# A change to a kernel

A Trainium2 kernel in raw Bass. Each change is traced through the code before it is run; then its result is given, and at the end why.

## The inputs

The reference program's inputs, by name, type and shape:

~~~text
L0_attn_x: float32 [2, 1024, 128]
L0_attn_Wq: float32 [128, 128]
L0_attn_Wk: float32 [128, 128]
L0_attn_Wv: float32 [128, 128]
L0_attn_Wbeta: float32 [128, 32]
L0_attn_bbeta: float32 [32]
L0_attn_Wo: float32 [128, 128]
L0_attn_bo: float32 [128]
L0_attn_ln_gamma: float32 [128]
L0_attn_ln_beta: float32 [128]
L0_ffn_router_w: float32 [8, 128]
L0_ffn_w1: float32 [8, 128, 512]
L0_ffn_w2: float32 [8, 512, 128]
L0_c: float32 [2, 128]
L0_wmod: float32 [128, 768]
~~~

## The kernel

This version passes the check below. Parts that the changes do not touch are left out, as marked.

~~~python
import numpy as np
import concourse.bass as bass
from concourse import mybir
from contextlib import ExitStack
F32 = mybir.dt.float32
BF16 = mybir.dt.bfloat16
U32 = mybir.dt.uint32
ALU = mybir.AluOpType
ACT = mybir.ActivationFunctionType
AX = mybir.AxisListType
P = 128
B, S, DM = 2, 1024, 128
# ... lines 13 to 15 left out
NE, FF = 8, 512
TOPK = 2
# ... lines 18 to 22 left out
LOGIT_MAX = float(np.log(0.999 / 0.001))
TG = 4
GPB = S // (TG * P)
GROUPS = B * GPB
# ... lines 27 to 52 left out
_widths = [("ident", P), ("gk", NSUB * P), ("own", P), ("cq", P), ("ck", P), ("kbias", NSUB),
           ("qbias", NSUB), ("later", P), ("hmask", HG), ("smask", SW), ("tri", P), ("spread", P), ("tile_half", TG * 2 * BPT), ("blk", BPT),
           ("cos", GROUPS * TG * ROPE_HALF), ("sin", GROUPS * TG * ROPE_HALF), ("keep", GROUPS), ("iota", NE), ("pid", GROUPS * TG * TOPK), ("to_token", GROUPS * TG * TOPK),
# ... lines 56 to 63 left out
def constants():
# ... lines 65 to 94 left out
    g, at = np.divmod(np.arange(GROUPS * TG * TOPK), TG * TOPK)
    c[:, COL["pid"]] = (g * P + r) * TG * TOPK + at
    c[:, COL["to_token"]] = PAIRS + (g * P + r) * TG + at // TOPK - c[:, COL["pid"]]
# ... lines 98 to 101 left out
class Event:
    def __init__(self, sem, per, ahead):
        self.sem, self.per, self.ahead = sem, per, per if ahead else 0
    def now(self, step, k=None):
        return step * self.per + (self.ahead + (self.per if k is None else k))
    def before(self, step, k=None):
        assert self.ahead
        return step * self.per + (self.per if k is None else k)
class Part:
    def __init__(self, g, step, lo, hi, banks):
        self.g, self.step, self.lo, self.hi = g, step, lo, hi
        self.n = hi - lo
        self.tiles = range(lo, hi)
        self.T_y, self.T_o, self.T_n, self.T_l, self.T_h = banks
        self.stats = 2 * (2 * lo + 1) if lo else 0
def program(nc, x_d, wall_d, wo_d, rows_d, rwt_d, w1_d, w2_d, ct_d, wmod_d, const_d, bo_d, out_d):
# ... lines 118 to 128 left out
    with ctx:
        def sb(name, shape, dt=F32):
            return ctx.enter_context(nc.sbuf_tensor(name, shape, dt))
        def sem(name):
            return ctx.enter_context(nc.semaphore(name))
        ahead_of = {"dve": [], "act": [], "pe": [], "pool": [], "sp": []}
        def event(name, per, ahead=None):
            e = Event(sem(name), per, ahead)
            if ahead:
                ahead_of[ahead].append(e)
            return e
# ... lines 140 to 201 left out
        fq = sb("fq", [P, TG * HC, NSUB])
        m1 = carve(TG, 2 * H, ROPE_HALF)
        m2 = carve(TG, 2 * H, ROPE_HALF)
        m3 = carve(TG, 2 * H, ROPE_HALF)
        m4 = carve(TG, 2 * H, ROPE_HALF)
        rot = carve(TG, 2 * H, DH)
        rexp = carve(TG, 2 * H, DH)
        phi = carve(TG, 2 * H, DH)
        qi = carve(TG, H, C, DH)
        ks = carve(TG, H, C, DH)
        v1 = sb("v1", [P, 2, TG, H, E1])
        vx = carve(2, TG, BPT, H * E1)
        qx = carve(TG, BPT, HG, BLK)
        fqx = carve(TG, BPT, HG, BLK)
        kT = sb("kT", [P, GT])
        fkT = sb("fkT", [P, GT])
        qiT = sb("qiT", [P, 2, GT])
        state = carve(NB, 2, PW)
        sbd = carve(2, BPT, 2, SW)
        s_sb = sb("s_sb", [P, 2, NHG, P])
        wts = sb("wts", [P, 2, H, BLK])
        den = sb("den", [P, TG, H])
        rden = sb("rden", [P, TG, H])
        y = sb("y", [P, TG, H, DH])
        yT = sb("yT", [P, GT])
        z3 = sb("z3", [P, TG, DM])
        n2 = sb("n2", [P, TG, DM])
# ... lines 229 to 235 stand in the diff
        oh = sb("oh", [P, TG, TOPK, NE])
        msk = sb("msk", [P, TG, NE], BF16)
        pre = sb("pre", [P, GROUPS + 2, NE], BF16)
        group_count = sb("group_count", [P, NE])
        rm = sb("rm", [P, TG, TOPK, NE])
        rk = sb("rk", [P, TG, TOPK])
        ov = sb("ov", [P, TG, TOPK])
        sl = sb("sl", [P, TG, TOPK])
        idx = sb("idx", [P, GROUPS, TG, TOPK], U32)
        shifted = sb("shifted", [P, TG, TOPK])
        dl = sb("dl", [P, TG])
        de = sb("de", [P, TG])
        dp = sb("dp", [P, TG])
        carve = carver()
        w1t = sb("w1t", [P, 2, FF])
        w2t = sb("w2t", [P, 2, FT, DM])
        xb = carve(2, CT, RW)
        lastx = sb("lastx", [NE, RW])
        last_p = sb("last_p", [P, 2, DM])
        ones_col = sb("ones_col", [P, 1])
        lastT = sb("lastT", [P, NE + 1])
        lastO = sb("lastO", [P, NE])
        lastR = sb("lastR", [NE, 2, DM])
        bT = carve(2, CAP)
        hid = carve(2, FT, CAP)
        meta = sb("meta", [P, 2, CT, 2])
        orow = carve(2, CT, DM)
# ... lines 263 to 274 left out
        ps = ctx.enter_context(nc.psum_tensor("ps", [P, 8, 512], F32))
        S_ps = ps[:, 0:NHG, 0:P]
        D_ps = ps[:, 0:NHG, P:2 * P]
        T0 = ps[:, 0, :]
        T4 = ps[:, 4, :]
        T5 = ps[:, 5, :]
        T6 = ps[:, 6, :]
        T7 = ps[:, 7, :]
        O_ps = ps[:, 6, 0:H * E1]
        Z_ps = ps[:, 4, 0:TG * HC]
        T7_top = ps[:, 7, 256:512]
        U_ps = ps[:, 7, 0:2 * BPT * PW].rearrange("p (a j w) -> p a j w", a=2, w=PW)
# ... lines 287 to 339 left out
        tk = event("k_T_ps", 1)
        tfk = event("fk_T_ps", 1)
        tqi = event("qi_T_ps", 2)
        qx_done = event("qx_done", 1)
        fqx_done = event("fqx_done", 1)
        kT_done = event("kT_done", 1)
        fkT_done = event("fkT_done", 1)
        qiT_done = event("qiT_done", 2)
        scored = event("heads_scored", TG, "pe")
        s_copied = event("s_copied", TG, "act")
        w_done = event("weights_done", TG, "dve")
        u_ps = event("u_ps", TG)
        st_done = event("state_done", 2 * NB, "dve")
        sbd_done = event("state_masked", TG)
        att_ps = event("attention_ps", TG, "pe")
        den_done = event("den_done", TG)
        rden_done = event("rden_done", TG)
        y_done = event("y_done", TG, "dve")
        yT_ps = event("yT_ps", 1)
        yT_done = event("yT_done", 1)
        o_ps = event("wo_ps", 1, "pe")
        z3_done = event("z3_done", TG)
        x2_done = event("x2_done", TG)
        n2_done = event("n2_done", TG)
        n2T = event("n2T_ps", 1)
        h2T_done = event("h2T_done", 1)
        h2_ps = event("h2_rows_ps", 1)
# ... lines 367 to 383 stand in the diff
        w2_in = [event(f"w2_in{u}", 16) for u in range(2)]
        xb_in = [event(f"xb_in{u}", 16) for u in range(2)]
        s_lastx, s_lastT, s_lastT_sb = sem("last_in"), sem("last_T"), sem("last_T_sb")
        bT_ps = [event(f"slots_T_ps{u}", 1) for u in range(2)]
        bT_done = [event(f"slots_T{u}", 3, "dve") for u in range(2)]
        meta_done = [event(f"slot_meta{u}", 1) for u in range(2)]
        up_ps = [event(f"up_ps{u}", 2 * FT, "pe") for u in range(2)]
        hid_done = [event(f"hidden{u}", 2 * FT, "act") for u in range(2)]
        r_ps = [event(f"rows_ps{u}", CT, "pe") for u in range(2)]
        last_done = [event(f"last_products{u}", FT, "dve") for u in range(2)]
        r_done = [event(f"rows_done{u}", CT + 1, "dve") for u in range(2)]
        osc = [event(f"rows_out{u}", 16 * CT) for u in range(2)]
        outs_left = [event(f"outs_left{u}", 1, "sp") for u in range(2)]
        s_lastO, s_lastR, s_lastS = sem("last_out_T"), sem("last_out_rows"), sem("last_rows_out")
        s_yb = [sem(f"pairs_in{g}") for g in range(GROUPS)]
        s_yt = [sem(f"tokens_in{g}") for g in range(GROUPS)]
        s_rowgate = sem("gates_of_last_expert")
        s_prep = sem("last_rows_prepared")
        s_ys, s_yo = sem("pairs_combined"), sem("out_ready")
        s_out = sem("out_written")
        def made(n, a):
            return 2 * (n - 1) + a + 1
        def whole(g):
            return Part(g, g, 0, TG, (T6, T7, T4, T7_top, ps[:, 3, :] if g < GROUPS - 2 else T4))
        half_a = Part(GROUPS - 1, GROUPS - 1, 0, TG // 2, (T4, T5, T4, T4, T5))
        half_b = Part(GROUPS - 1, GROUPS, TG // 2, TG, (T6, T7, T6, T6, T7))
        def rope_table(name, g, lo, hi):
# ... lines 411 to 414 left out
        def decay_banks(g):
            return (T4, T5) if g else (ps[:, 1, :], T0)
        def proj_bank(g, t):
            return ps[:, 5 - t % 2 if g else 4 + t % 2, :]
        def row_bank(u, a):
            return ps[:, 6 + (u * CT + a) % 2, :]
# ... lines 421 to 424 left out
        def id_table(name, p):
            return K[name].rearrange("p (g t k) -> p g t k", g=GROUPS, k=TOPK)[:, p.g, p.lo:p.hi]
        block = ctx.enter_context(nc.Block())
        def apart(eng):
            eng.sem_inc(s_apart, 1)
# ... lines 430 to 494 left out
        def _(pool):
# ... lines 496 to 502 left out
            def dispatch(p, lo, hi):
                if lo == p.lo * TOPK:
                    pool.wait_ge(s_filled, 16 * 18)
                    pool.wait_ge(row_done.sem, row_done.now(p.step))
                    pool.wait_ge(idx_done.sem, idx_done.now(p.step))
                    pool.wait_ge(wrow_done.sem, wrow_done.now(p.step))
                    pool.wait_ge(prow_done.sem, prow_done.now(p.step))
                apart(pool)
# ... lines 511 to 518 left out
            def residual_bias(g):
# ... lines 520 to 522 left out
                g_.tensor_tensor(x_, x_, group_table(attn_b, g), ALU.add).then_inc(xb_done.sem, 1)
            def keys_decayed(g):
                pool.wait_ge(phi_done.sem, phi_done.now(g))
                pool.wait_ge(ex_done.sem, ex_done.now(g))
                for t in range(TG):
                    f = ex[:, (2 * TG + t) * HC:(2 * TG + t + 1) * HC].rearrange("p (h c) -> p h c", c=C)
                    g_.tensor_tensor(ks[:, t], phi[:, t, H:2 * H, :].unsqueeze(2).to_broadcast([P, H, C, DH]),
                                     f.unsqueeze(3).to_broadcast([P, H, C, DH]), ALU.mult).then_inc(ks_done.sem, 1)
# ... lines 531 to 549 left out
            for p in (half_a, half_b):
                dispatch(p, p.lo * TOPK, p.hi * TOPK)
            def rows_out(u, i, lo, hi):
                for a in range(lo, hi):
                    pool.wait_ge(r_done[u].sem, r_done[u].now(i, rows_made(2 * i + u, a)))
                    apart(pool)
# ... lines 556 to 561 left out
            def last_rows_out(n):
                pool.wait_ge(s_prep, 3)
                pool.wait_ge(s_lastR, n + 1)
                apart(pool)
# ... lines 566 to 572 left out
        def _(act):
# ... lines 574 to 581 left out
            def inv_std(p, n):
# ... lines 583 to 585 left out
                act.wait_ge(log_done.sem, log_done.now(p.step, n + 1))
# ... lines 587 to 664 left out
            def output_T(p):
                act.wait_ge(yT_ps.sem, yT_ps.now(p.step))
                a_.copy(yT[:, p.lo * P:p.hi * P], p.T_y[:, p.lo * P:p.hi * P]).then_inc(yT_done.sem, 1)
            def second_input(p):
                act.wait_ge(n2T.sem, n2T.now(p.step))
                at = bass.ds(p.g, 1)
                a_.activation(h2T[:, p.lo * P:p.hi * P], p.T_n[:, p.lo * P:p.hi * P], ACT.Identity, bias=modc[:, 2, at], scale=modc[:, 3, at]).then_inc(h2T_done.sem, 1)
            def pair_rows(p):
                act.wait_ge(h2_ps.sem, h2_ps.now(p.step))
                for k in range(TOPK):
                    a_.copy(row[:, p.g, p.lo:p.hi, k, 0:DM], p.T_h.rearrange("p (t c) -> p t c", c=DM)[:, p.lo:p.hi]).then_inc(row_done.sem, 1)
            def gap(p):
                act.wait_ge(dl_done.sem, dl_done.now(p.step))
                a_.activation(de[:, p.lo:p.hi], dl[:, p.lo:p.hi], ACT.Exp).then_inc(de_done.sem, 1)
# ... lines 679 to 683 left out
            def act_body(g, more):
# ... lines 685 to 721 left out
                else:
                    output_T(half_a)
                    inv_std(half_a, 0)
                    inv_std(half_a, 1)
                    second_input(half_a)
                    output_T(half_b)
                    pair_rows(half_a)
                    gap(half_a)
                    inv_std(half_b, 0)
                    inv_std(half_b, 1)
                    second_input(half_b)
                    pair_rows(half_b)
                    gap(half_b)
# ... lines 735 to 764 left out
            for i in range(NE // 2):
                for u in range(2):
                    for k, (f, n) in enumerate(UPS):
# ... lines 768 to 772 left out
                        a_.activation(hid[:, u, f, c0:c0 + cn], ps[:, k % 4, 0:cn], ACT.Silu).then_inc(hid_done[u].sem, 1)
# ... lines 774 to 781 left out
        def _(dve):
# ... lines 783 to 794 left out
            def layernorm(src, at, done, first, lo=0, hi=TG, ready=None):
# ... lines 796 to 799 left out
                for t in range(lo, hi):
                    dve.wait_ge(done, first + (t - lo + 1))
                    apart(dve)
                    v_.bn_aggr(mv[:, at, t, :], st6[:, at, t, :]).then_inc(done, 1)
                dve.wait_ge(done, first + 2 * (hi - lo))
                v_.tensor_scalar(ve[:, at, lo:hi], mv[:, at, lo:hi, 1], LN_EPS, None, ALU.add).then_inc(done, 1)
# ... lines 806 to 810 left out
            def shifts(n, lo, hi):
                dve.wait_ge(s_rstd, n)
                v_.scalar_tensor_tensor(shift[:, lo:hi], mv[:, lo:hi, :, 0], -1.0, rstd[:, lo:hi], ALU.mult, ALU.mult).then_inc(s_shift, 1)
# ... lines 814 to 817 left out
            def rope_products(g, lo=0, hi=TG):
                dve.wait_ge(raw_done.sem, raw_done.now(g, hi))
                uv = raw[:, lo:hi, 0:2 * DM].rearrange("p t (h r d) -> p t h r d", r=2, d=ROPE_HALF)
                for n, (m_, r, name) in enumerate(((m1, 0, "cos"), (m2, 1, "sin"), (m3, 0, "sin"), (m4, 1, "cos"))):
                    v_.tensor_tensor(m_[:, lo:hi], uv[:, :, :, r, :], rope_table(name, g, lo, hi), ALU.mult).then_inc(rope_a.sem, hi - lo)
                    if n == 3 and hi == TG and g:
                        block_rates(g)
            def block_rates(g):
                dve.wait_ge(sum_ps.sem, sum_ps.now(g))
                v_.tensor_tensor(sums[:], decay_banks(g)[0][:, 448:448 + BPT].unsqueeze(1).to_broadcast([P, TG * 2, BPT]),
                                 K["tile_half"].rearrange("p (a b) -> p a b", b=BPT), ALU.mult).then_inc(sums_done.sem, 1)
            def rotated(g):
# ... lines 830 to 832 left out
                v_.scalar_tensor_tensor(rv[:, :, 0, :], flat(m1), 1.0, flat(m2), ALU.add, ALU.subtract).then_inc(rot_done.sem, 1)
                v_.scalar_tensor_tensor(rv[:, :, 1, :], flat(m3), 1.0, flat(m4), ALU.add, ALU.add).then_inc(rot_done.sem, 1)
# ... lines 835 to 838 left out
            def decayed_queries(g):
                dve.wait_ge(phi_done.sem, phi_done.now(g))
                dve.wait_ge(ex_done.sem, ex_done.now(g))
                for t in range(TG):
                    f = ex[:, (TG + t) * HC:(TG + t + 1) * HC].rearrange("p (h c) -> p h c", c=C)
                    v_.tensor_tensor(qi[:, t], phi[:, t, 0:H, :].unsqueeze(2).to_broadcast([P, H, C, DH]),
                                     f.unsqueeze(3).to_broadcast([P, H, C, DH]), ALU.mult).then_inc(qi_done.sem, 1)
            def queries_T(g):
# ... lines 847 to 849 left out
                for j in range(HG):
                    f = v_.tensor_scalar(qx[:, :, :, j, :].rearrange("p t b s -> p (t b) s"),
                                         T4.rearrange("p (n s) -> p n s", s=BLK), K["hmask"][:, j:j + 1], None, ALU.mult)
# ... lines 853 to 856 left out
            def states(g, t, first=False):
                dve.wait_ge(u_ps.sem, u_ps.now(g, t + 1))
                for j in range(BPT):
                    n = BPT * t + j
                    for a in range(2):
# ... lines 862 to 872 left out
                        v_.scalar_tensor_tensor(state[:, (n + 1) % NB, a, :], state[:, n, a, :], dec[:, g % 2, at:at + 1],
                                                U_ps[:, a, j, :], ALU.mult, ALU.add).then_inc(st_done.sem, 1)
            def mask_states(g, t):
# ... lines 876 to 881 left out
                v_.tensor_tensor(sbd[:, t % 2].rearrange("p j a (h w) -> p (j a) h w", w=PW),
                                 state[:, BPT * t:BPT * (t + 1)].rearrange("p j a w -> p (j a) w").unsqueeze(2).to_broadcast(pairs),
                                 K["smask"].rearrange("p (h w) -> p h w", w=PW).unsqueeze(1).to_broadcast(pairs), ALU.mult).then_inc(sbd_done.sem, 1)
            def gated(g, t):
# ... lines 886 to 890 left out
                v_.scalar_tensor_tensor(wts[:, t % 2].rearrange("p (a h) t -> p a (h t)", a=NHG), s_sb[:, t % 2], 0.0,
                                        D_ps, ALU.max, ALU.mult).then_inc(w_done.sem, 1)
            def normed(g, t):
                dve.wait_ge(att_ps.sem, att_ps.now(g, t + 1))
                ov_ = O_ps.rearrange("p (h e) -> p h e", e=E1)
                v_.tensor_scalar(den[:, t, :], ov_[:, :, DH], DEN_EPS, None, ALU.add).then_inc(den_done.sem, 1)
                dve.wait_ge(den_done.sem, den_done.now(g, t + 1))
                v_.reciprocal(rden[:, t, :], den[:, t, :]).then_inc(rden_done.sem, 1)
                dve.wait_ge(rden_done.sem, rden_done.now(g, t + 1))
                v_.tensor_tensor(y[:, t], ov_[:, :, 0:DH], rden[:, t, :].unsqueeze(2).to_broadcast([P, H, DH]), ALU.mult).then_inc(y_done.sem, 1)
            def own_norm(p):
                dve.wait_ge(o_ps.sem, o_ps.now(p.step))
                layernorm(p.T_o.rearrange("p (t c) -> p t c", c=DM), 0, stats_b.sem, stats_b.now(p.g, p.stats), p.lo, p.hi)
                ag = attn_g[:].rearrange("p b g c -> p (b g) c")[:, bass.ds(p.g, 1), :].rearrange("p a c -> p (a c)")
                for t in p.tiles:
                    v_.scalar_tensor_tensor(z3[:, t, :], p.T_o[:, t * P:(t + 1) * P], mv[:, 0, t, 0:1], ag, ALU.subtract, ALU.mult).then_inc(z3_done.sem, 1)
                dve.wait_ge(rstd_done.sem, rstd_done.now(p.step, 1))
                dve.wait_ge(xb_done.sem, xb_done.now(p.g))
                for t in p.tiles:
                    dve.wait_ge(z3_done.sem, z3_done.now(p.g, t + 1))
                    x_ = rows_of(X, p.g)[:, t, :]
                    v_.scalar_tensor_tensor(x_, z3[:, t, :], rstd[:, 0, t:t + 1], x_, ALU.mult, ALU.add).then_inc(x2_done.sem, 1)
            def second_statistics(p):
                layernorm(rows_of(X, p.g), 0, stats_b.sem, stats_b.now(p.g, p.stats + 2 * p.n + 1), p.lo, p.hi,
                          ready=lambda t: (x2_done.sem, x2_done.now(p.g, t + 1)))
            def second_norm(p):
                dve.wait_ge(rstd_done.sem, rstd_done.now(p.step, 2))
                for t in p.tiles:
                    v_.tensor_scalar(n2[:, t, :], rows_of(X, p.g)[:, t, :], mv[:, 0, t, 0:1], rstd[:, 0, t:t + 1], ALU.subtract, ALU.mult).then_inc(n2_done.sem, 1)
# ... lines 920 to 928 stand in the diff
                    dve.wait_ge(mx_done.sem, mx_done.now(p.g, t + 1))
                    apart(dve)
                    v_.max_index(ix[:, t, :], mx[:, t, :], lg[:, t, :]).then_inc(ix_done.sem, 1)
                v_.tensor_tensor(dl[:, at], mx[:, at, 1], mx[:, at, 0], ALU.subtract).then_inc(dl_done.sem, 1)
                dve.wait_ge(ix_done.sem, ix_done.now(p.g, p.hi))
                v_.tensor_copy(ef[:, at], ix[:, at, 0:TOPK]).then_inc(choice_steps.sem, 1)
                dve.wait_ge(choice_steps.sem, choice_steps.now(p.step, 1))
                v_.tensor_tensor(oh[:, at], K["iota"].unsqueeze(1).unsqueeze(1).to_broadcast([P, p.n, TOPK, NE]),
                                 ef[:, at].unsqueeze(3).to_broadcast([P, p.n, TOPK, NE]), ALU.is_equal).then_inc(choice_steps.sem, 1)
                dve.wait_ge(choice_steps.sem, choice_steps.now(p.step, 2))
                v_.tensor_tensor(msk[:, at], oh[:, at, 0, :], oh[:, at, 1, :], ALU.add).then_inc(choice_steps.sem, 1)
            def counted(p):
                dve.wait_ge(choice_steps.sem, choice_steps.now(p.step, 3))
                v_.tensor_reduce(group_count[:], msk[:, p.lo:p.hi].rearrange("p t e -> p e t"), AX.X, ALU.add).then_inc(count_done.sem, 1)
                dve.wait_ge(count_done.sem, count_done.now(p.step, 1))
                v_.tensor_tensor(pre[:, p.step + 1, :], pre[:, p.step, :], group_count[:], ALU.add).then_inc(count_done.sem, 1)
            def slot(p):
                at = slice(p.lo, p.hi)
                dve.wait_ge(rk_ps.sem, rk_ps.now(p.step))
                rkv = p.T_l[:, 64:64 + TG * NE].rearrange("p (t e) -> p t e", e=NE)
                v_.tensor_tensor(rm[:, at], oh[:, at], rkv[:, at].unsqueeze(2).to_broadcast([P, p.n, TOPK, NE]), ALU.mult).then_inc(slot_steps.sem, 1)
                dve.wait_ge(slot_steps.sem, slot_steps.now(p.step, 1))
                v_.tensor_reduce(rk[:, at], rm[:, at], AX.X, ALU.add).then_inc(slot_steps.sem, 1)
                dve.wait_ge(slot_steps.sem, slot_steps.now(p.step, 2))
                v_.tensor_scalar(ov[:, at], rk[:, at], float(CAP), 1e6, ALU.is_ge, ALU.mult).then_inc(slot_steps.sem, 1)
                v_.scalar_tensor_tensor(sl[:, at], ef[:, at], float(CAP), rk[:, at], ALU.mult, ALU.add).then_inc(slot_steps.sem, 1)
                dve.wait_ge(slot_steps.sem, slot_steps.now(p.step, 4))
                v_.tensor_tensor(idx[:, p.g, at], sl[:, at], ov[:, at], ALU.add).then_inc(idx_done.sem, 1)
# ... lines 957 to 970 stand in the diff
                at = g * TG
                for t in range(TG):
                    f = v_.tensor_tensor(gh[:, t], row[:, g, t, 0, 0:DM], gate_b[:, g // GPB, g % GPB, :], ALU.mult)
                f.then_inc(s_gated_h, 1)
                dve.wait_ge(s_gated_h, g + 1)
                x_ = rows_of(X, g)
                v_.tensor_tensor(x_, x_, gh[:], ALU.add).then_inc(s_resid, 1)
                dve.wait_ge(s_resid, g + 1)
            def gate_tables():
                dve.wait_ge(s_gate, 2)
                gv = mod_b[:]
                v_.tensor_scalar(gsign[:], gv, 0.0, 2.0, ALU.is_ge, ALU.mult).then_inc(s_gate, 1)
                v_.tensor_scalar(gates[:], gv, -1.0, 0.25, ALU.mult, ALU.max).then_inc(s_gate, 1)
                dve.wait_ge(s_gate, 4)
                v_.tensor_tensor(gabs[:], gates[:], gv, ALU.max).then_inc(s_gate, 1)
                dve.wait_ge(s_gate, 5)
                for n in range(2):
                    v_.scalar_tensor_tensor(gates[:, :, n, :], gsign[:, :, n, :], -1.0, gabs[:, :, n, :], ALU.add, ALU.mult).then_inc(s_gate, 1)
                dve.wait_ge(s_gate, 7)
                dve.wait_ge(s_vecs, 1)
                def per_group(v):
                    return v.unsqueeze(2).to_broadcast([P, B, GPB, DM])
                for out_, j in ((attn_g, 1), (attn_b, 2)):
                    v_.tensor_tensor(out_[:], per_group(gates[:, :, 0, :]),
                                     vecs[:, j * DM:(j + 1) * DM].unsqueeze(1).unsqueeze(1).to_broadcast([P, B, GPB, DM]), ALU.mult).then_inc(s_tables, 1)
                v_.tensor_copy(gate_b[:], per_group(gates[:, :, 1, :])).then_inc(s_tables, 1)
                dve.wait_ge(s_tables, 3)
            def dve_body(g, more):
# ... lines 999 to 1013 left out
                if g == GROUPS - 1:
                    weights(whole(g - 1))
# ... lines 1016 to 1023 left out
                if more:
                    decayed_queries(n)
                    factors_T(n)
                    dve.wait_ge(st_done.sem, st_done.now(g))
                    v_.tensor_scalar(state[:, 0], state[:, 0], K["keep"][:, bass.ds(n, 1)], None, ALU.mult).then_inc(carry_done.sem, 1)
                    normed(g, 3)
                    if g:
                        weights(whole(g - 1))
                        counted(whole(g - 1))
                    own_norm(whole(g))
                    gated(n, 0)
                    states(n, 0)
                    second_statistics(whole(g))
                    mask_states(n, 0)
                    gated(n, 1)
                    if m < GROUPS:
                        clipped_logits(m)
                    states(n, 1)
                    second_norm(whole(g))
                    mask_states(n, 1)
                    choice(whole(g))
                else:
                    own_norm(half_a)
                    normed(g, 2)
                    second_statistics(half_a)
                    second_norm(half_a)
                    normed(g, 3)
                    choice(half_a)
                    own_norm(half_b)
# ... lines 1053 to 1063 stand in the diff
            dve.wait_ge(s_ce, 1)
            v_.tensor_scalar(c_s[:], c_e[:], 1.0, None, ALU.add).then_inc(s_cs, 1)
            dve.wait_ge(s_cs, 2)
            v_.reciprocal(c_e[:], c_s[:]).then_inc(s_cs, 1)
            dve.wait_ge(s_cs, 3)
            v_.tensor_tensor(c_silu[:], cT[:], c_e[:], ALU.mult).then_inc(s_csilu, 1)
            shifts(1, 1, 2)
            dve.wait_ge(s_vec, 16)
            v_.tensor_copy(bias_row[:].rearrange("o (t h) -> o t h", t=TG),
                           vec_row[:, 3 * DM:ROWV].unsqueeze(1).to_broadcast([1, TG, HC])).then_inc(s_biasrow, 1)
            dve.wait_ge(s_vecp, 1)
            v_.tensor_copy(vecs[:], ps[:, 1, 0:ROWV]).then_inc(s_vecs, 1)
            def modulation(n, bank):
                j = 2 * n
                mc = ps[:, bank, 0:2 * B].rearrange("p (j b) -> p j b", b=B)
                dve.wait_ge(s_modc, n + 1)
                for b in range(B):
                    v_.tensor_copy(modc[:, j:j + 2, b * GPB:(b + 1) * GPB], mc[:, :, b:b + 1].to_broadcast([P, 2, GPB])).then_inc(s_modc_sb, 1)
                dve.wait_ge(s_modc_sb, 3 * n + 2)
                v_.tensor_scalar(modc[:, j + 1:j + 2, :], modc[:, j + 1:j + 2, :], 1.0, None, ALU.add).then_inc(s_modc_sb, 1)
            modulation(0, 0)
            dve.wait_ge(s_csilu, 1)
            v_.tensor_copy(c_rep[:], c_silu[:].unsqueeze(2).to_broadcast([P, B, P])).then_inc(s_crep, 1)
            modulation(1, 3)
            dve.wait_ge(s_const, 16)
            v_.tensor_copy(tri_b[:], K["tri"]).then_inc(s_trib, 1)
            v_.tensor_copy(later_b[:], K["later"]).then_inc(s_trib, 1)
# ... lines 1091 to 1100 left out
            v_.tensor_copy(mod_b[:].rearrange("p b n c -> p (b n c)"), ps[:, 2, :]).then_inc(s_gate, 2)
# ... lines 1102 to 1136 left out
            def last_indices():
# ... lines 1138 to 1140 left out
                for n in range(2):
                    v_.tensor_tensor(last_idx[:, n:n + 1], last_id[:], K["skip_last"][0:NE, n:n + 1], ALU.add).then_inc(s_prep, 1)
                v_.tensor_scalar(last_b[:], last_id[:], float(PAIRS + NTOK // B), None, ALU.is_ge).then_inc(s_prep, 1)
# ... lines 1144 to 1146 left out
                v_.scalar_tensor_tensor(last_gate[0:NE], gate_d[0:NE], last_b[:], gate_b[0:NE, 0, 0, :], ALU.mult, ALU.add).then_inc(s_prep, 1)
            def row_gates():
# ... lines 1149 to 1151 left out
                v_.tensor_scalar(second[:], row_id[:], float(PAIRS + NTOK // B), None, ALU.is_ge).then_inc(s_rowgate, 1)
                dve.wait_ge(s_rowgate, 2)
                for a in range(CT):
                    v_.scalar_tensor_tensor(row_gate[:, a, :], gate_d, second[:, a:a + 1], gate_b[:, 0, 0, :], ALU.mult, ALU.add).then_inc(s_rowgate, 1)
            def gated_rows_of_last(i, lo, hi):
                for a in range(lo, hi):
                    dve.wait_ge(s_rowgate, a + 3)
                    dve.wait_ge(r_ps[1].sem, r_ps[1].now(i, a + 1))
                    v_.scalar_tensor_tensor(orow[:, 1, a, :], row_bank(1, a)[:, 0:P], meta[:, 1, a, 1:2], row_gate[:, a, :],
                                            ALU.mult, ALU.mult).then_inc(r_done[1].sem, 1)
            def rows(u, i, lo, hi):
                if lo == 0:
                    dve.wait_ge(meta_done[u].sem, meta_done[u].now(i))
                for a in range(lo, hi):
                    dve.wait_ge(r_ps[u].sem, r_ps[u].now(i, a + 1))
                    v_.tensor_scalar(orow[:, u, a, :], row_bank(u, a)[:, 0:P], meta[:, u, a, 1:2], None, ALU.mult).then_inc(r_done[u].sem, 1)
            def last_products(u, i):
                dve.wait_ge(w2_in[u].sem, w2_in[u].now(i))
                dve.wait_ge(hid_done[u].sem, hid_done[u].now(i, FT))
                v_.tensor_scalar(last_p[:, u], w2t[:, u, 0, :], hid[:, u, 0, 0:1], None, ALU.mult).then_inc(last_done[u].sem, 1)
                for f in range(1, FT):
                    dve.wait_ge(last_done[u].sem, last_done[u].now(i, f))
                    v_.scalar_tensor_tensor(last_p[:, u], w2t[:, u, f, :], hid[:, u, f, 0:1], last_p[:, u], ALU.mult, ALU.add).then_inc(last_done[u].sem, 1)
# ... lines 1175 to 1203 left out
            v_.tensor_scalar(lastR[:, 0, :], T4[0:NE, 0:P], lastx[:, DM + 1:RW], None, ALU.mult).then_inc(s_lastR, 1)
# ... lines 1205 to 1210 left out
            v_.scalar_tensor_tensor(lastR[:, 1, :], T5[0:NE, 0:P], lastx[:, DM + 1:RW], last_gate[0:NE], ALU.mult, ALU.mult).then_inc(s_lastR, 1)
            gated_rows_of_last(i, FA, CT)
            for g in range(GROUPS):
                dve.wait_ge(s_yb[g], 16)
                v_.tensor_tensor(ys[:, g], yb[:, g, :, 0, :], yb[:, g, :, 1, :], ALU.add).then_inc(s_ys, 1)
                dve.wait_ge(s_ys, 3 * g + 1)
                v_.tensor_tensor(ys[:, g], ys[:, g], output_gate(g), ALU.mult).then_inc(s_ys, 1)
                dve.wait_ge(s_ys, 3 * g + 2)
                v_.tensor_tensor(ys[:, g].rearrange("p t c -> p (t c)"), ys[:, g].rearrange("p t c -> p (t c)"), X[:, g], ALU.add).then_inc(s_ys, 1)
            for g in range(GROUPS):
                dve.wait_ge(s_ys, 3 * g + 3)
                dve.wait_ge(s_yt[g], 16)
                v_.tensor_tensor(yo[:, g], ys[:, g], yt[:, g], ALU.add).then_inc(s_yo, 1)
        @block.tensor
        def _(pe):
# ... lines 1226 to 1229 left out
            mm(ps[:, 1, 0:ROWV], ones_row[:], vec_row[:], start=True, stop=True).then_inc(s_vecp, 1)
            pe.wait_ge(s_wmod, 16)
            pe.wait_ge(s_csilu, 1)
            def modulation(bank, js):
                for n, j in js:
                    f = mm(ps[:, bank, n * B:(n + 1) * B], wmod[:, j * DM:(j + 1) * DM], c_silu[:], start=True, stop=True)
# ... lines 1236 to 1241 left out
            def keep_streaming(bank, n):
                for _ in range(n):
                    mm(bank.rearrange("p (n c) -> p n c", c=P), ident_b[:], later_b[:].unsqueeze(1).to_broadcast([P, 4, P]), start=True, stop=True)
# ... lines 1245 to 1307 left out
            def decayed_query_T(g):
# ... lines 1309 to 1311 left out
                for a in range(2):
                    for t in range(TG):
                        f = tr(ps[:, 4 + a, t * P:(t + 1) * P], qi[:, t, a * HALF:(a + 1) * HALF].rearrange("p h c d -> p (h c d)"))
                    f.then_inc(tqi.sem, 1)
            def attention(g, t):
                pe.wait_ge(y_done.sem, y_done.now(g, t) if t else y_done.before(g))
                pe.wait_ge(w_done.sem, w_done.now(g, t + 1))
                apart(pe)
# ... lines 1320 to 1332 left out
            def adds(g, t, first=False):
                if t:
                    pe.wait_ge(st_done.sem, st_done.now(g, 2 * t * BPT))
                    if t == 2 and g:
                        pe.wait_ge(slot_steps.sem, slot_steps.before(g, 1))
# ... lines 1338 to 1348 left out
            def scores(g, t):
                pe.wait_ge(w_done.sem, w_done.now(g, t) if t else w_done.before(g))
                apart(pe)
                def head_groups(w, j, st, mv_, **kw):
                    at = w * P
                    for hg in range(NHG):
                        r = slice(hg * 32, hg * 32 + 32)
                        f = mm(ps[j * BLK:(j + 1) * BLK, hg, at:at + P], st(r), mv_(r),
                               skip_group_check=True, tile_position=(hg * 32, j * BLK), **kw)
                    return f
                for hg in range(NHG):
                    mm(ps[:, hg, 0:P], ident_b[:], later_b[:], start=True, stop=False, skip_group_check=True)
# ... lines 1361 to 1372 left out
                for t in p.tiles:
                    f = tr(p.T_y[:, t * P:(t + 1) * P], y[:, t].rearrange("p h d -> p (h d)"))
                f.then_inc(yT_ps.sem, 1)
            def input_back(p):
                if p.T_o is T7:
                    pe.wait_ge(st_done.sem, st_done.now(p.g))
                pe.wait_ge(keep_done.sem, keep_done.now(p.g))
                for t in p.tiles:
                    mm(p.T_o[:, t * P:(t + 1) * P], h_keep[:, t * P:(t + 1) * P], ident, start=(t == p.lo), stop=False,
                       is_transpose=True, skip_group_check=True)
            def out_project(p):
                pe.wait_ge(yT_done.sem, yT_done.now(p.step))
                for t in p.tiles:
                    f = mm(p.T_o[:, t * P:(t + 1) * P], yT[:, t * P:(t + 1) * P], wo[:], start=False, stop=True,
                           skip_group_check=True)
                f.then_inc(o_ps.sem, 1)
            def second_T(p):
                for t in p.tiles:
                    pe.wait_ge(n2_done.sem, n2_done.now(p.g, t + 1))
                    f = tr(p.T_n[:, t * P:(t + 1) * P], n2[:, t, :])
                f.then_inc(n2T.sem, 1)
            def route(p):
                pe.wait_ge(h2T_done.sem, h2T_done.now(p.step))
                for t in p.tiles:
                    f = mm(p.T_l[:, t * NE:(t + 1) * NE], h2T[:, t * P:(t + 1) * P], rwt[:], start=True, stop=True)
                f.then_inc(lg_ps.sem, 1)
                for t in p.tiles:
# ... lines 1400 to 1406 stand in the diff
                at = lambda t: p.T_l[:, 64 + t * NE:64 + p.hi * NE]
                mm(at(p.lo), tri_b[:], msk[:, p.lo:p.hi].rearrange("p t e -> p (t e)"), start=True, stop=False, skip_group_check=True)
                for t in range(p.lo, p.hi - 1):
                    mm(at(t + 1).rearrange("p (t e) -> p t e", e=NE), ones_b[:],
                       msk[:, t:t + 1, :].to_broadcast([P, p.hi - t - 1, NE]), start=False, stop=False, skip_group_check=True)
                mm(at(p.lo).rearrange("p (t e) -> p t e", e=NE), ones_b[:],
                   pre[:, p.step:p.step + 1, :].to_broadcast([P, p.n, NE]), start=False, stop=True, skip_group_check=True).then_inc(rk_ps.sem, 1)
            def pe_body(g, more):
                n, m = g + 1, g + 2
                if g == GROUPS - 1:
                    scores(g, 2)
                    ranks(whole(g - 1))
                else:
                    if g:
                        ranks(whole(g - 1))
                        pe.wait_ge(row_done.sem, row_done.now(g - 1))
                    scores(g, 2)
                adds(g, 2)
                if more:
                    exponents(n)
                attention(g, 1)
                adds(g, 3)
                if more:
                    query_T(n)
                scores(g, 3)
                if more:
                    query_factors_T(n)
# ... lines 1434 to 1444 left out
                    keep_streaming(T6, 3)
                    adds(n, 0)
                    keep_streaming(T6, 3)
# ... lines 1448 to 1454 left out
                    else:
                        keep_streaming(T4, 3)
# ... lines 1457 to 1459 left out
                    keep_streaming(T4, 2)
                    second_T(whole(g))
                    pe.wait_ge(w_done.sem, w_done.now(n, 2))
                    keep_streaming(ps[:, 0, :], 2)
                    route(whole(g))
                    if m < GROUPS:
                        project(m, 1, TG)
                else:
                    pe.wait_ge(row_done.sem, row_done.before(g))
                    input_back(half_a)
                    output_T(half_a)
                    pe.wait_ge(y_done.sem, y_done.now(g, 2))
                    keep_streaming(T6, 5)
                    out_project(half_a)
                    attention(g, 2)
                    pe.wait_ge(w_done.sem, w_done.now(g))
                    keep_streaming(ps[:, 0, :], 4)
                    attention(g, 3)
                    second_T(half_a)
                    input_back(half_b)
                    output_T(half_b)
                    route(half_a)
                    out_project(half_b)
                    ranks(half_a)
                    keep_streaming(ps[:, 0, :], 12)
                    second_T(half_b)
                    keep_streaming(ps[:, 0, :], 3)
# ... lines 1487 to 1493 stand in the diff
            pe.wait_ge(s_biasrow, 1)
            logit_bias(0)
            decay_logits(0)
            pe.wait_ge(s_crep, 1)
            for b in range(B):
                for n, j in enumerate((2, 5)):
                    f = mm(ps[:, 2, (2 * b + n) * DM:(2 * b + n + 1) * DM], c_rep[:, b, :], wmod[:, j * DM:(j + 1) * DM], start=True, stop=True)
            f.then_inc(s_modb, 1)
            pe.wait_ge(s_const, 16)
            pe.wait_ge(s_trib, 3)
            keep_streaming(ps[:, 3, :], 4)
            exponents(0)
            pe.wait_ge(s_small, 32)
            keep_streaming(ps[:, 3, :], 2)
            query_T(0)
            key_T(0, (T6, T7))
            query_factors_T(0)
            pe.wait_ge(s_gate, 2)
            keep_streaming(ps[:, 3, :], 5)
            pe.wait_ge(qx_done.sem, qx_done.now(0))
            pe.wait_ge(fqx_done.sem, fqx_done.now(0))
            pe.wait_ge(kT_done.sem, kT_done.now(0))
            pe.wait_ge(fkT_done.sem, fkT_done.now(0))
            scores(0, 0)
            adds(0, 0, first=True)
            decayed_query_T(0)
            scores(0, 1)
            adds(0, 1)
            attention(0, 0)
            keep_streaming(T4, 2)
# ... lines 1524 to 1530 left out
            def slots_T(u, i):
# ... lines 1532 to 1536 left out
                for a in range(CT):
                    f = tr(ps[:, 4 + a // 4, (a % 4) * P:(a % 4 + 1) * P], xb[:, u, a, 0:DM])
                f.then_inc(bT_ps[u].sem, 1)
            def up(u, i, lo, hi):
# ... lines 1541 to 1543 left out
                for k in range(lo, hi):
# ... lines 1545 to 1552 left out
                    mm(ps[:, k % 4, 0:cn], w1t[:, u, f * P:(f + 1) * P], bT[:, u, c0:c0 + cn], start=True, stop=True).then_inc(up_ps[u].sem, 1)
            def down(u, i, lo, hi):
                if lo == 0:
                    pe.wait_ge(w2_in[u].sem, w2_in[u].now(i))
                for a in range(lo, hi):
                    if a >= 2:
                        pe.wait_ge(r_done[u].sem, r_done[u].now(i, rows_made(2 * i + u, a - 2)))
                    else:
                        made_ = CT + (a if a + 1 < 2 else 1)
                        if u:
                            pe.wait_ge(r_done[0].sem, r_done[0].now(i, made_))
                        else:
                            pe.wait_ge(r_done[1].sem, r_done[1].before(i, made_))
                    for f in range(FT):
                        pe.wait_ge(hid_done[u].sem, hid_done[u].now(i, UPS.index((f, int(a >= FA))) + 1))
                        m = mm(row_bank(u, a)[:, 0:P], hid[:, u, f, 1 + a * P:1 + (a + 1) * P], w2t[:, u, f, :], start=(f == 0), stop=(f == FT - 1))
                    if a == last_at(2 * i + u):
                        pe.wait_ge(last_done[u].sem, last_done[u].now(i))
                        m = mm(row_bank(u, a)[:, P:P + 1], last_p[:, u], ones_col[:], start=True, stop=True)
                    m.then_inc(r_ps[u].sem, 1)
            def expert(u, i, after):
                up(u, i, 0, UPS_A)
                down(u, i, 0, FA)
                if after:
                    slots_T(*after)
                up(u, i, UPS_A, len(UPS))
                down(u, i, FA, CT - 1)
# ... lines 1580 to 1585 stand in the diff
                expert(1, i, (0, i + 1))
                down(1, i, CT - 1, CT)
            i = NE // 2 - 1
            expert(0, i, (1, i))
            down(0, i, CT - 1, CT)
            up(1, i, 0, 1)
            pe.wait_ge(r_done[0].sem, r_done[0].now(i, rows_made(NE - 2, CT - 2) + 1))
            tr(T4[0:NE, 0:P], lastO[:]).then_inc(s_lastO, 1)
            up(1, i, 1, UPS_A)
            down(1, i, 0, FA)
            up(1, i, UPS_A, len(UPS) - 1)
            pe.wait_ge(r_done[1].sem, r_done[1].now(i, rows_made(NE - 1, FA - 1) + 1))
            tr(T5[0:NE, 0:P], lastO[:]).then_inc(s_lastO, 1)
            up(1, i, len(UPS) - 1, len(UPS))
            down(1, i, FA, CT)
_OUT = ((B, S, DM), "float32")
def kernel(**inputs):
    import concourse.bacc as _bacc
    from concourse.bass_utils import run_bass_kernel_spmd as _run
    a = {k: np.asarray(v) for k, v in inputs.items()}
    arrays = {
        "x": a["L0_attn_x"],
        "wall": np.concatenate([a["L0_attn_Wq"], a["L0_attn_Wk"], a["L0_attn_Wv"], a["L0_attn_Wbeta"]], axis=1),
        "wo": a["L0_attn_Wo"],
        "rows": np.concatenate([a["L0_attn_bo"], a["L0_attn_ln_gamma"], a["L0_attn_ln_beta"], a["L0_attn_bbeta"]])[None, :],
        "rwt": a["L0_ffn_router_w"].T,
        "w1": a["L0_ffn_w1"],
# ... lines 1613 to 1625 left out
~~~

## The check

Each version is built for the chip and then run in the instruction-level simulator with its race detector on. The run must end, and the outputs must be finite and agree with the reference within bounds. A version can fail by a data race, a semaphore race, a deadlock, NaN or inf, wrong values, a read of memory that it has not written, or a refusal by the build. The simulator fills memory that was never written with NaN and refuses most reads of bytes that still belong to an earlier tile. The race detector takes semaphore waits and drains, with what follows from them, as order. Queue order serves between TensorE's matmuls and transposes, except in the row-tile case below; on another engine it does not order a compute instruction's write after an earlier compute instruction's read, whatever the distance. It also counts as data races, when nothing orders them, two engines on one PSUM bank and 32-partition quadrant, reads included; two matmuls from different row tiles of one tiling mode into one bank and quadrant; and two Pool instructions in which different Q7 cores both read or both write the same 16 partitions, the cores being counted from each operand's start partition. A wait on an engine's compute instruction covers its earlier compute instructions. Most reads of SBUF or PSUM bytes last written under another tensor's name are refused, padding included.

## Change 1, to the kernel above

~~~diff
--- before.py
+++ after.py
@@ -229,7 +229,6 @@
         h2T = sb("h2T", [P, GT])
         gh = sb("gh", [P, TG, DM])
         row = sb("row", [P, GROUPS, TG, TOPK, RW])
-        lg = sb("lg", [P, TG, NE])
         mx = sb("mx", [P, TG, NE])
         ix = sb("ix", [P, TG, NE], U32)
         ef = sb("ef", [P, TG, TOPK])
@@ -367,17 +366,16 @@
         row_done = event("h2_rows", 2, "act")
         s_gated_h, s_resid = sem("gated_h2"), sem("input_with_gated_h2")
         lg_ps = event("logits_ps", 1)
-        lg_done = event("logits_done", 1)
         mx_done = event("top_done", TG)
         ix_done = event("top_index", TG)
         choice_steps = event("choice_steps", 3)
         count_done = event("group_counted", 2)
         rk_ps = event("rank_ps", 1)
-        slot_steps = event("slot_steps", 6, "dve")
+        slot_steps = event("slot_steps", 4, "dve")
         idx_done = event("slot_index", 1)
         dl_done = event("logit_gap", 1)
         de_done = event("gap_exp", 1)
-        wrow_done = event("row_weights", 2)
+        wrow_done = event("row_weights", 4)
         prow_done = event("row_ids", 1)
         s_scat = sem("dispatched_rows")
         w1_in = [event(f"w1_in{u}", 16) for u in range(2)]
@@ -920,9 +918,7 @@
             def choice(p):
                 at = slice(p.lo, p.hi)
                 dve.wait_ge(lg_ps.sem, lg_ps.now(p.step))
-                v_.tensor_copy(lg[:, at], p.T_l[:, 0:TG * NE].rearrange("p (t e) -> p t e", e=NE)[:, at]).then_inc(lg_done.sem, 1)
-                dve.wait_ge(lg_done.sem, lg_done.now(p.step))
-                apart(dve)
+                lg = p.T_l[:, 0:TG * NE].rearrange("p (t e) -> p t e", e=NE)
                 for t in p.tiles:
                     v_.max(mx[:, t, :], lg[:, t, :]).then_inc(mx_done.sem, 1)
                 for t in p.tiles:
@@ -957,14 +953,14 @@
             def weights(p):
                 at = slice(p.lo, p.hi)
                 dve.wait_ge(de_done.sem, de_done.now(p.step))
-                v_.tensor_scalar(dp[:, at], de[:, at], 1.0, None, ALU.add).then_inc(slot_steps.sem, 1)
-                dve.wait_ge(slot_steps.sem, slot_steps.now(p.step, 5))
+                v_.tensor_scalar(dp[:, at], de[:, at], 1.0, None, ALU.add).then_inc(wrow_done.sem, 1)
+                dve.wait_ge(wrow_done.sem, wrow_done.now(p.step, 1))
                 w_ = row[:, p.g, at, :, DM + 1]
                 v_.reciprocal(w_[:, :, 0], dp[:, at]).then_inc(wrow_done.sem, 1)
-                dve.wait_ge(wrow_done.sem, wrow_done.now(p.step, 1))
+                dve.wait_ge(wrow_done.sem, wrow_done.now(p.step, 2))
                 v_.tensor_tensor(w_[:, :, 1], w_[:, :, 0], de[:, at], ALU.mult).then_inc(wrow_done.sem, 1)
-                v_.scalar_tensor_tensor(shifted[:, at], ef[:, at], float(NE - 1), id_table("to_token", p), ALU.is_equal, ALU.mult).then_inc(slot_steps.sem, 1)
-                dve.wait_ge(slot_steps.sem, slot_steps.now(p.step, 6))
+                v_.scalar_tensor_tensor(shifted[:, at], ef[:, at], float(NE - 1), id_table("to_token", p), ALU.is_equal, ALU.mult).then_inc(wrow_done.sem, 1)
+                dve.wait_ge(wrow_done.sem, wrow_done.now(p.step))
                 v_.tensor_tensor(row[:, p.g, at, :, DM:DM + 1].bitcast(U32).rearrange("p t k o -> p t (k o)"), shifted[:, at],
                                  id_table("pid", p), ALU.add).then_inc(prow_done.sem, 1)
             def residual(g):
@@ -1053,11 +1049,11 @@
                     second_statistics(half_b)
                     slot(half_a)
                     second_norm(half_b)
+                    weights(half_a)
                     counted(half_a)
-                    weights(half_a)
                     choice(half_b)
+                    weights(half_b)
                     slot(half_b)
-                    weights(half_b)
             statistics(0)
             dve.wait_ge(s_c, 16)
             v_.tensor_scalar(c_s[:], cT[:], -80.0, None, ALU.max).then_inc(s_cs, 1)
@@ -1400,7 +1396,6 @@
                     f = tr(p.T_h[:, t * P:(t + 1) * P], h2T[:, t * P:(t + 1) * P])
                 f.then_inc(h2_ps.sem, 1)
             def ranks(p):
-                pe.wait_ge(lg_done.sem, lg_done.now(p.step))
                 pe.wait_ge(choice_steps.sem, choice_steps.now(p.step, 3))
                 if p.step:
                     pe.wait_ge(count_done.sem, count_done.now(p.step - 1))
@@ -1487,7 +1482,7 @@
                     route(half_b)
                     keep_streaming(ps[:, 0, :], 5)
                     ranks(half_b)
-                    keep_streaming(ps[:, 0, :], 34)
+                    keep_streaming(ps[:, 0, :], 52)
             norm_T(0)
             modulation(3, ((0, 3), (1, 4)))
             project(0, 0, TG)
@@ -1580,6 +1575,7 @@
             slots_T(0, 0)
             pe.wait_ge(s_lastx, 16)
             tr(T6[:, 0:NE], lastx[:, 0:DM]).then_inc(s_lastT, 1)
+            keep_streaming(ps[:, 0, :], 4)
             for i in range(NE // 2 - 1):
                 expert(0, i, (1, i))
                 down(0, i, CT - 1, CT)
~~~

### Trace

1. The hunks, in order.
 - The SBUF tensor `lg` goes.
 - Event `lg_done` goes; `slot_steps` drops from 6 to 4 per step; `wrow_done` rises from 2 to 4.
 - `choice`: the PSUM-to-SBUF copy, its wait and one `apart(dve)` go; `lg` becomes a view of `p.T_l`.
 - `weights`: the counts of `dp` and `shifted` move to `wrow_done`.
 - Tail of `dve_body`: `weights(half_a)` precedes `counted(half_a)`; `weights(half_b)` precedes `slot(half_b)`.
 - `ranks`: the `lg_done` wait goes.
 - `keep_streaming(ps[:, 0, :], 34)` becomes 52.
 - A `keep_streaming(ps[:, 0, :], 4)` follows the transpose of `lastx`.

2. Operands. `v_.max(mx[:, t, :], lg[:, t, :])` now reads 8 fp32 values of PSUM per partition and writes SBUF. `v_.max_index(ix, mx, lg)` has one SBUF input and one PSUM input. The Trainium skill allows VectorE to read PSUM at element alignment and limits a VectorE instruction to one PSUM tensor input, exempting the match-load and find-index pair; there is only one here. `route` writes `p.T_l[:, t * NE:(t + 1) * NE]` and the view takes the same columns, 0 to 31 of `T_l`, so each byte read was written by a matmul. The exact match still compares equal bits, as `max` copies from those words.

3. Is PSUM bank 7 safe while `choice(whole(g))` reads it for longer? `whole(g)` has `T_l` = `T7_top`, bank 7. `U_ps` is also in bank 7, written by `adds`. PE order after `route(whole(g))`: `project(m, 1, TG)` on `proj_bank`, banks 4 and 5, then the next body. That body runs `ranks(whole(g-1))` first, or after `scores(g, 2)` when g is 3; `scores` writes banks 0 to NHG-1, with 32-row groups so at most bank 3. Then comes `adds(g, 2)`. `adds(n, 0)` precedes `route`; `adds(g, 2)` and `adds(g, 3)` follow `ranks`. So the next PE write to bank 7 is in `ranks`.

4. What orders `ranks` after the reads, with `lg_done` gone? It keeps `pe.wait_ge(choice_steps.sem, choice_steps.now(p.step, 3))`. On DVE, `dve.wait_ge(ix_done.sem, ix_done.now(p.g, p.hi))` stands before the `ef` copy, which stands before the third choice step. For g = 0 that is `ix_done` 4, then choice count 3. Every `max` and `max_index` has finished by then, and each wait is carried to PE. The removed wait was implied.

5. Same question for the halves. Half A: `T_l` = T4, `T_h` = T5. After `lg_ps` PE writes `h2` rows to T5, then `out_project(half_b)` to T7, then `ranks(half_a)` in T4. ACT's `pair_rows(half_a)` reads T5; its `second_input(half_a)` read of T4 came before `h2T_done`, which `route` awaits. `output_T(half_b)` on ACT reads T6. Half B: `T_l` = T6, `T_h` = T7; PE then streams into bank 0 and goes to `ranks(half_b)`. No second engine meets DVE in bank 4 or 6. For `whole(2)` the `h2` rows go to T4, not to bank 7. The ACT lines for bank 7 are partly left out; in `whole(g)`, the printed ACT sources `T_y`, `T_h` and `T_n` avoid it.

6. The old `lg_done` wait also drained DVE. Does any reuse lean on that? `mx` of group g is rewritten after the `dl` read of group g-1; `weights(whole(g-1))` waits `de_done`, which follows `dl_done`, before `choice(whole(g))`. `ix` was read by the `ef` copy, awaited through choice count 1. `ef` was last read by `sl`, covered by slot count 4, and `shifted`, covered by the `wrow_done` wait. `oh` was read by `rm`, covered by slot count 1. `msk` was read by the count, awaited, and by PE, covered through `rk_ps`. The two halves use tiles 0–1 and 2–3, which are disjoint.

7. `slot_steps` at 4: `rm` 1, `rk` 2, `ov` and `sl` 3 and 4, all in `slot`. The advance is `per`, now 4, so `now(g-1, 1)` = 4(g-1)+5 = 4g+1, equal to `before(g, 1)`. `adds(g, 2)` thus still waits for `rm` of group g-1 to have read bank 7. The printed code has no wait on counts 5 or 6.

8. `wrow_done` at 4, step s: `dp` 4s+1, awaited; reciprocal 4s+2, awaited by `now(step, 2)`; product 4s+3; `shifted` 4s+4, awaited by `now(step)`. All increments come from DVE in order, and 4s+4 needs both last ones. Pool's `wrow_done.now(p.step)` gives 4s+4, which includes both weight columns. The id write is under `prow_done`, also awaited. ACT's next `de` write waits on a `dl` issued after 4s+4 was awaited, so the reads of `de` are over.

9. Does the tail order deadlock, or mix counts? `weights(half_a)` needs `gap(half_a)`; ACT does it before `inv_std(half_b, 0)`, which DVE has already needed in `own_norm(half_b)`. `weights(half_b)` needs `gap(half_b)`, after `pair_rows(half_b)`, after `h2_ps` from `route(half_b)`; PE reaches that before `ranks(half_b)`. `ranks(half_b)` needs `counted(half_a)` and `choice(half_b)`, both earlier on DVE. `slot(half_b)` then waits for `rk_ps`. With `dp` off `slot_steps`, running `weights(half_b)` first does not add to slot counts, so slot step 4 is again 1 to 4. No cycle appears.

10. Streaming. The 52 matmuls use bank 0, whose readers `gated` and the score copies precede the earlier `pe.wait_ge(w_done.sem, w_done.now(g))`. The added four come before the first `up`, so Silu reads of bank 0 come later and `up` overwrites with `start=True`. On the printed lines, DVE at that time works on T6 or SBUF. The matmuls read `ident_b` and `later_b`; their declarations are left out. They are group-independent and were read by the streaming just before, but whether they sit apart from `xb`'s arena cannot be checked here.

11. The removed `apart(dve)` stood between a wait and `v_.max`. Now `dve.wait_ge(lg_ps...)` stands directly in front of `v_.max`. `apart` only increments `s_apart`, which no printed line awaits. The wait itself still precedes the read. The `apart` before `max_index` remains. Whether the builder minds a wait next to `max` is the remaining uncertainty; the Trainium skill does not say.

12. Weighing: no fault was found on the printed lines. The riskiest new access is `max_index` on bank 7, beside `U_ps` and the rank matmuls; the choice-count-3 wait in `ranks`, with `adds` queued behind it, closes it. The forecast is a pass, with small doubt on `apart` and the unseen declarations.

Verdict before the run: it passes the check (chance of passing: 80 in 100).

### Result

The version passed the check. It also gave the right result on a Trainium2 chip.

## Why change 1 passed

A near version deadlocked:

~~~text
DeadlockException: Deadlock detected!
simulate(): machine quiescent with 14 timeline(s) still parked — deadlock:
  Core 0: DVE waits for an instruction of its own.
  Core 0: DVE is stuck at I-2312 (Reciprocal, kernel.py:959): slot_steps (Sem201) is 31 and must be >= 35. DVE I-2315 (TensorScalarPtr, kernel.py:962) would add 1, but comes 2 instructions after this wait, on the same engine; 4 more instructions would add to it.
  Core 0: SP is stuck at I-89 (DMACopy, kernel.py:458): dispatched_rows (Sem207) is 448 and must be >= 512. PL I-336 (DMACopy, kernel.py:511) would add 
~~~

From that version to this one:

~~~diff
--- before.py
+++ after.py
@@ -372,9 +372,9 @@
         count_done = event("group_counted", 2)
         rk_ps = event("rank_ps", 1)
-        slot_steps = event("slot_steps", 6, "dve")
+        slot_steps = event("slot_steps", 4, "dve")
         idx_done = event("slot_index", 1)
         dl_done = event("logit_gap", 1)
         de_done = event("gap_exp", 1)
-        wrow_done = event("row_weights", 2)
+        wrow_done = event("row_weights", 4)
         prow_done = event("row_ids", 1)
         s_scat = sem("dispatched_rows")
@@ -954,12 +954,12 @@
                 at = slice(p.lo, p.hi)
                 dve.wait_ge(de_done.sem, de_done.now(p.step))
-                v_.tensor_scalar(dp[:, at], de[:, at], 1.0, None, ALU.add).then_inc(slot_steps.sem, 1)
-                dve.wait_ge(slot_steps.sem, slot_steps.now(p.step, 5))
+                v_.tensor_scalar(dp[:, at], de[:, at], 1.0, None, ALU.add).then_inc(wrow_done.sem, 1)
+                dve.wait_ge(wrow_done.sem, wrow_done.now(p.step, 1))
                 w_ = row[:, p.g, at, :, DM + 1]
                 v_.reciprocal(w_[:, :, 0], dp[:, at]).then_inc(wrow_done.sem, 1)
-                dve.wait_ge(wrow_done.sem, wrow_done.now(p.step, 1))
+                dve.wait_ge(wrow_done.sem, wrow_done.now(p.step, 2))
                 v_.tensor_tensor(w_[:, :, 1], w_[:, :, 0], de[:, at], ALU.mult).then_inc(wrow_done.sem, 1)
-                v_.scalar_tensor_tensor(shifted[:, at], ef[:, at], float(NE - 1), id_table("to_token", p), ALU.is_equal, ALU.mult).then_inc(slot_steps.sem, 1)
-                dve.wait_ge(slot_steps.sem, slot_steps.now(p.step, 6))
+                v_.scalar_tensor_tensor(shifted[:, at], ef[:, at], float(NE - 1), id_table("to_token", p), ALU.is_equal, ALU.mult).then_inc(wrow_done.sem, 1)
+                dve.wait_ge(wrow_done.sem, wrow_done.now(p.step))
                 v_.tensor_tensor(row[:, p.g, at, :, DM:DM + 1].bitcast(U32).rearrange("p t k o -> p t (k o)"), shifted[:, at],
                                  id_table("pid", p), ALU.add).then_inc(prow_done.sem, 1)
~~~

The easiest place to break was the tail, where `weights(half_b)` now runs before `slot(half_b)`. A wait on a shared counter counts increments, not which instruction made them. That rule follows from the code's `Event.now` and is confirmed by the message.

The near version still counted `dp` on `slot_steps`, with 6 per step, and waited for `slot_steps.now(p.step, 5)`. For `half_b` (step 4) that is 24 + 6 + 5 = 35. Steps 0 to 3 leave 30 and `dp` makes 31, exactly the message's value. The missing counts are the four of `slot(half_b)`, later on the same engine; `shifted`, I-2315, comes after the wait too. So DVE waits for itself at the Reciprocal. SP's stall at 448 of 512 likely follows, since Pool's `dispatch` needs `half_b`'s `idx_done` and `wrow_done`.

In this version `dp` counts on `wrow_done`, 4 per step, and the line that keeps it right is `dve.wait_ge(wrow_done.sem, wrow_done.now(p.step, 1))`. At step 4 it needs 17: 16 from earlier steps plus `dp` itself. `slot_steps` is then counted by `slot` alone, 4 per step. In the parent, `slot(half_b)` came first, so 35 was reached.

The removed `lg` copy is safe because `ranks` still waits for choice count 3, which follows every `max_index`.

The trace in hindsight. The forecast was right. Step 9 decided it, on the counts of steps 7 and 8: with `dp` off `slot_steps`, running `weights(half_b)` first disturbs no slot count. Steps 4 and 5 rightly closed the direct PSUM reads.



Step 10 left open the declarations of `ident_b` and `later_b`, and its "DVE at that time works on T6 or SBUF" rests on left-out lines for the added four matmuls. Step 5's account of ACT sources also leans on left-out lines. The simulator run settles that no race was reported there and that the build accepts `max` straight after its wait, step 11's doubt. The right result on the chip was observed separately.

To carry over. When a block is moved ahead of another on the same engine, check whether both count on one semaphore: a wait for a count that includes the later block's increments deadlocks, so recompute each threshold in the new order.
